# A change to a kernel

A Trainium2 kernel in raw Bass. Each change is traced through the code before it is run; then its result is given, and at the end why.

## The inputs

From the reference program:

~~~python
kernel_name = 'mk_metaformer_d4_conv_nhwc768_r4_ae4983'
~~~

The reference program's inputs, by name, type and shape:

~~~text
x: float32 [4, 16, 16, 192]
L0_conv_qkv_w: float32 [144, 48]
L0_conv_proj_w: float32 [192, 192]
L0_conv_proj_b: float32 [192]
L0_ffn_Wg: float32 [3, 192]
L0_ffn_W1: float32 [3, 192, 768]
L0_ffn_b1: float32 [3, 768]
L0_ffn_W2: float32 [3, 768, 192]
L0_ffn_b2: float32 [3, 192]
L1_conv_w1: complex64 [4, 48, 48]
L1_conv_b1: complex64 [4, 48]
L1_conv_w2: complex64 [4, 48, 48]
L1_conv_b2: complex64 [4, 48]
L1_conv_Wb: float32 [192, 192]
L1_conv_bb: float32 [192]
L1_ffn_w_router: float32 [192, 8]
L1_ffn_wi: float32 [8, 192, 768]
L1_ffn_wo: float32 [8, 768, 192]
L2_conv_w_qkv: float32 [576, 192]
L2_conv_b_qkv: float32 [576]
L2_conv_lora_A: float32 [12, 192]
L2_conv_lora_B: float32 [576, 12]
L2_conv_w_proj: float32 [192, 192]
L2_conv_b_proj: float32 [192]
L2_conv_rel_pos_h: float32 [31, 16]
L2_conv_rel_pos_w: float32 [31, 16]
L2_ffn_Wg: float32 [192, 8]
L2_ffn_W1: float32 [8, 192, 768]
L2_ffn_b1: float32 [8, 768]
L2_ffn_W2: float32 [8, 768, 192]
L2_ffn_b2: float32 [8, 192]
L3_conv_qkv_w: float32 [192, 576]
L3_conv_qkv_b: float32 [576]
L3_conv_FacTu_w: float32 [192, 16]
L3_conv_q_facts_w: float32 [16, 16]
L3_conv_v_facts_w: float32 [16, 16]
L3_conv_FacTv_w: float32 [16, 192]
L3_conv_rel_pos_h: float32 [95, 16]
L3_conv_rel_pos_w: float32 [95, 16]
L3_conv_proj_w: float32 [192, 192]
L3_conv_proj_b: float32 [192]
L3_ffn_Wg: float32 [3, 192]
L3_ffn_W1: float32 [3, 192, 768]
L3_ffn_b1: float32 [3, 768]
L3_ffn_W2: float32 [3, 768, 192]
L3_ffn_b2: float32 [3, 192]
~~~

## The kernel

This version passes the check below. Parts that the changes do not touch are left out, as marked.

~~~python
import itertools
from contextlib import ExitStack
import numpy as np
import concourse.bass as bass
from concourse import mybir
F32 = mybir.dt.float32
F32R = mybir.dt.float32r
I32 = mybir.dt.int32
U32 = mybir.dt.uint32
ALU = mybir.AluOpType
ACT = mybir.ActivationFunctionType
AX_X = mybir.AxisListType.X
# ... lines 13 to 15 left out
HC = 96
# ... lines 17 to 25 left out
FF = 768
FCH = FF // P
# ... lines 28 to 36 left out
DMA = 16
# ... lines 38 to 53 left out
        self.eng, self.sem, self.count, self.base = eng, sem, 0, None
# ... lines 55 to 59 left out
        self.before, self.per, self.count, self.base = self.count, per, 0, i * per + self.count
# ... lines 61 to 63 left out
class Net:
    def __init__(self, nc, ctx, dram):
# ... lines 66 to 83 left out
        self.w1 = sb("w1", [P, 2, 2, FF])
        self.w2 = sb("w2", [P, 2, FCH, D])
        self.b1 = sb("b1", [P, 2, FCH])
        self.b2 = sb("b2", [P, 2, D])
        self.area = sb("area", [P, 2 * FCH * TOK])
        self.hidden = self.area[:, :].rearrange("p (b f t) -> p b f t", b=2, f=FCH)
        self.psum = ctx.enter_context(nc.psum_tensor("psum", [P, 8, 512], F32))
# ... lines 91 to 93 left out
        self.ones = sb("ones", [P, P])
        self.ones_r = sb("ones_r", [P, P], F32R)
        self.shift = sb("shift", [P, 2, 2, 2, P], F32R)
        self.v_stage = sb("v_stage", [P, 2, HEADS, 32])
        self.mix_chan = sb("mix_chan", [P, IMG_TOK])
        self.probs_t = [of.rearrange("p (b k t) -> p b k t", b=2, k=2) for of in (
            self.area[:, 0:4 * IMG_TOK], self.area[:, 4 * IMG_TOK:8 * IMG_TOK], self.x_wide[:, 0, :])]
        self.rel_pick = sb("rel_pick", [2 * SIDE - 1, IMG_TOK])
        self.head_mask = sb("head_mask", [HC, 6])
        self.q_dram = nc.dram_tensor("q_scratch", [2, 2, 3, HC, IMGS, IMG_TOK], F32, kind="Internal").ap()
        self.k_dram = nc.dram_tensor("k_scratch", [2, 2, HC, IMGS, IMG_TOK], F32, kind="Internal").ap()
        self.sorted_dram = nc.dram_tensor("sorted_scratch", [E_MOE * SLOTS_MAX + 2 * TOK, ROW], F32, kind="Internal").ap()
        self.sum_dram = nc.dram_tensor("sum_scratch", [TOK + SLOTS_MAX, D], F32, kind="Internal").ap()
        self.zeros = sb("zeros", [P, 1, ROW])
        self.experts = Experts(self)
        self.onehot_dram = nc.dram_tensor("onehot_scratch", [P, IMG_TOK], F32, kind="Internal").ap()
        self.o_dram = nc.dram_tensor("o_scratch", [IMGS, HEADS, IMG_TOK, HD], F32, kind="Internal").ap()
    def sb(self, name, shape, dt=F32):
        return self.ctx.enter_context(self.nc.sbuf_tensor(name, shape, dt))
    def sem(self, name):
        self.sems.append(self.nc.alloc_semaphore(name))
        return self.sems[-1]
    def recycle_semaphores(self):
        self.nc.clear_and_free_semaphores(self.sems)
        self.nc.all_engine_barrier()
        self.sems = []
class Mixer:
    def __init__(self, net, tag):
        self.tag = tag
        self.local = tag == "l0"
        self.w = net.sb(tag + "_w", [HC, 2, 3 * D])
        self.wp = net.sb(tag + "_wp", [HC, 2, D])
        self.pb = net.sb(tag + "_pb", [P, 1, D])
        if not self.local:
            self.bq = net.sb(tag + "_bq", [HC, 2, 2])
            self.bv = net.sb(tag + "_bv", [P, 1, D])
            self.rel_rows = net.sb(tag + "_rel_rows", [2 * SIDE - 1, 2, HC])
class Preparation:
    def __init__(self, net, l0, l2, l3, near, fourier):
        self.net, self.l2, self.l3 = net, l2, l3
        d, sb = net.dram, net.sb
        self.first_loaded = net.sem("prep_first_loaded")
        self.loaded_second = net.sem("prep_second_loaded")
        self.loaded = net.sem("prep_loaded")
        self.own = net.sem("prep_vector_chain")
        self.lowrank_ps = net.sem("prep_lowrank_psum")
        self.l3_mid = net.sem("prep_l3_mid")
        self.added = net.sem("prep_lowrank_added")
        self.lora_a = sb("lora_a", [12, D])
        self.lora_b = sb("lora_b", [12, 3 * D])
        self.fac_u = sb("fac_u", [16, D])
        self.fac_qv = sb("fac_qv", [16, 2, 16])
        self.fac_v = sb("fac_v", [16, 2, D])
        self.fac_mid = sb("fac_mid", [16, 2, D])
        def weights(m):
            yield m.w[:, :, :], d[m.tag + "_w"].rearrange("(k p) f -> p k f", p=HC)
            yield m.pb[:, :, :], d[m.tag + "_pb"].rearrange("(a u f) -> a u f", a=1, u=1).to_broadcast([P, 1, D])
            if not m.local:
                yield m.bq[:, :, :], d[m.tag + "_b"][0:2 * D].rearrange("(j k p) -> p j k", j=2, p=HC)
                yield m.bv[:, :, :], d[m.tag + "_b"][2 * D:3 * D].rearrange("(a u f) -> a u f", a=1, u=1).to_broadcast([P, 1, D])
                for n, axis in enumerate("hw"):
                    yield m.rel_rows[:, n, :], d[f"{m.tag}_rel_{axis}"]
            yield m.wp[:, :, :], d[m.tag + "_wp"].rearrange("(k p) f -> p k f", p=HC)
        half = TILES // 2
        x = d["x"].rearrange("(t p) c -> p t c", p=P)
        self.first = [(net.x_res[:, half * n:half * (n + 1), :], x[:, half * n:half * (n + 1), :]) for n in range(2)]
        self.first.append((net.ident[:, :], d["ident"]))
        self.second = [*weights(l0), (near.gather[:, :, :], d["near_gather"]), (near.spread[:, :, :], d["near_spread"])]
        self.third = [
            (self.lora_a[:, :], d["lora_a"]), (self.lora_b[:, :], d["lora_bt"]),
            (self.fac_u[:, :], d["fac_ut"]), (self.fac_v[:, :, :], d["fac_v"]),
            (self.fac_qv[:, 0, :], d["fac_qt"]), (self.fac_qv[:, 1, :], d["fac_vt"]),
            (net.rel_pick[:, :], d["rel_pick"]), (net.head_mask[:, :], d["head_mask"]), (net.onehot_dram, d["onehot"]), *weights(l2), *weights(l3), *fourier.loads(d),
        ]
    def low_rank_products(self, pe):
        ps = self.net.psum
        pe.wait_ge(self.loaded, DMA * len(self.third))
        for k in range(2):
            for piece in range(2):
                pe.matmul(ps[0:HC, 1 + 2 * k + piece, 0:288], self.lora_a[:, HC * k:HC * (k + 1)],
# ... lines 174 to 184 stand in the diff
        dve.wait_ge(self.loaded, DMA * len(self.third))
        for k in range(2):
            for piece in range(2):
                dve.wait_ge(done, 2 * k + piece + 1)
                w = self.l2.w[:, k, 288 * piece:288 * (piece + 1)]
                dve.tensor_tensor(w, ps[0:HC, 1 + 2 * k + piece, 0:288], w, ALU.add).then_inc(self.added, 1)
        dve.wait_ge(done, 6)
        for n in range(2):
            dve.tensor_copy(self.fac_mid[:, n, :], ps[0:16, 5, D * n:D * (n + 1)]).then_inc(self.l3_mid, 1)
        for k in range(2):
            for n in range(2):
                dve.wait_ge(done, 8 + 2 * k)
                w = self.l3.w[:, k, 2 * D * n:2 * D * n + D]
                dve.tensor_tensor(w, ps[0:HC, 6 + k, D * n:D * (n + 1)], w, ALU.add).then_inc(self.added, 1)
def load_input(net, near, prep):
    nc = net.nc
    first = DMA * len(prep.first)
    with nc.Block() as block:
        @block.sync
        def _(sp):
            start_loads(net, sp, prep.first[0::2], prep.first_loaded)
            sp.wait_ge(prep.first_loaded, first)
        @block.scalar
        def _(act):
            start_loads(net, act, prep.first[1::2], prep.first_loaded)
        @block.vector
        def _(dve):
            dve.memset(net.eps[:, 0:1], 1e-6)
            dve.memset(net.eps[:, 1:2], 1e-5)
            dve.memset(net.ones[:, :], 1.0)
            dve.memset(net.v_stage[:, :, :, :], 0.0).then_inc(prep.own, 1)
            dve.wait_ge(prep.own, 1)
            dve.memset(net.v_stage[:, :, :, HD:HD + 1], 1.0)
            dve.tensor_copy(net.ones_r[:, :], net.ones[:, :])
        @block.gpsimd
        def _(pool):
            nc.gpsimd.memset(near.padded, 0.0)
def keep_busy(net, pe, products, bank=3):
    for _ in range(products):
        pe.matmul(net.psum[:, bank, 0:P], net.ident[:, :], net.ident[:, :], start=True, stop=True)
BETWEEN_QUARTERS = 4, 6, 3
AFTER_NORM = 3
BEFORE_GATE = 7
BEFORE_COUNT = 14
# ... lines 229 to 235 stand in the diff
class Norm:
    BANKS = (0, 1), (4, 5), (6, 0), (1, 4)
    def __init__(self, net, n, gate=None, split=False):
        tag = f"ln{n}"
        self.net, self.which, self.gate, self.split = net, n % 2, gate, split
        self.warm = n > 0
        if split:
            self.tokens_high = net.sem(tag + "_tokens_high")
        self.x_chan_ready = net.sem(tag + "_x_chan_ready")
        self.gate_ps = net.sem(tag + "_gate_psum")
        self.res_ready = net.sem(tag + "_res_ready")
        self.stats_ready = net.sem(tag + "_stats")
        self.std_ready = net.sem(tag + "_std_ready")
        self.aggregated = net.sem(tag + "_aggregated")
        self.rstd_ready = net.sem(tag + "_rstd_ready")
        self.normed = net.sem(tag + "_normed")
        self.turned = net.sem(tag + "_turned")
    def stats(self, dve, q):
        net = self.net
        for t in (2 * q, 2 * q + 1):
            dve.bn_stats(net.bn[:, t, :], net.x_res[:, t, :]).then_inc(self.stats_ready, 1)
        dve.wait_ge(self.stats_ready, 2 * q + 2)
        for t in (2 * q, 2 * q + 1):
            dve.bn_aggr(net.mean_var[:, t, :], net.bn[:, t, :]).then_inc(self.aggregated, 1)
    def normalise(self, dve, q):
        net = self.net
        dve.wait_ge(self.std_ready, q + 1)
        dve.reciprocal(net.rstd[:, 2 * q:2 * q + 2], net.std[:, 2 * q:2 * q + 2]).then_inc(self.rstd_ready, 1)
        dve.wait_ge(self.rstd_ready, q + 1)
        for t in (2 * q, 2 * q + 1):
            ins = dve.tensor_scalar(net.x_norm[:, t, 0:D], net.x_res[:, t, :], net.mean_var[:, t, 0:1],
                                    net.rstd[:, t:t + 1], ALU.subtract, ALU.mult)
        ins.then_inc(self.normed, 1)
    def vector(self, dve, loaded=None):
        for q in range(-1, PAIRS_OF_TILES):
            if q + 1 < PAIRS_OF_TILES:
                if loaded:
                    dve.wait_ge(loaded[q + 1], DMA)
                self.stats(dve, q + 1)
            if q < 0:
                continue
            self.normalise(dve, q)
    def tensor(self, pe):
        net = self.net
        for q in range(PAIRS_OF_TILES):
            if q > 0 and self.warm:
                keep_busy(net, pe, BETWEEN_QUARTERS[2 if self.gate else self.which])
            pe.wait_ge(self.normed, q + 1)
            if q >= 2:
                pe.wait_ge(self.x_chan_ready, q)
            self.turn(pe, q, self.BANKS[q])
            if self.gate and q > 0:
                self.route(pe, q - 1)
        if self.gate:
            self.route(pe, PAIRS_OF_TILES - 1)
        elif self.warm:
            keep_busy(net, pe, AFTER_NORM)
    def turn(self, pe, q, banks):
        net = self.net
        for half in range(2):
            for k in range(2):
                ins = pe.transpose(net.psum[0:HC, banks[half], P * k:P * (k + 1)],
                                   net.x_norm[:, 2 * q + k, HC * half:HC * (half + 1)], net.ident[:, :])
            ins.then_inc(self.turned, 1)
    def route(self, pe, q):
        net, gate = self.net, self.gate
        if q == 0:
            pe.wait_ge(gate.loaded, DMA * len(gate.loads))
        pe.wait_ge(self.x_chan_ready, 2 * q + 2)
        for t in (2 * q, 2 * q + 1):
            for k in range(2):
                ins = pe.matmul(net.psum[:, 7, E_MOE * t:E_MOE * (t + 1)], net.x_chan[:, k, P * t:P * (t + 1)],
                                gate.w[:, k, :], start=(k == 0), stop=(k == 1))
        if q == PAIRS_OF_TILES - 1:
            ins.then_inc(self.gate_ps, 1)
    def bring_table(self, act):
        act.activation(self.net.table_in[:, :], self.net.eps[:, 0:1], ACT.Sqrt)
    def deviation(self, act, q):
        net = self.net
        act.wait_ge(self.aggregated, 2 * q + 2)
# ... lines 316 to 318 left out
        net = self.net
        for half in range(2):
# ... lines 321 to 332 left out
    def split_high(self, act, q):
        net, tiles = self.net, slice(2 * q, 2 * q + 2)
        act.wait_ge(self.normed, q + 1)
        act.copy(net.experts.high[:, tiles, :], net.x_norm[:, tiles, 0:D]).then_inc(self.tokens_high, 1)
    def split_low(self, dve, q):
        net, tiles = self.net, slice(2 * q, 2 * q + 2)
# ... lines 339 to 341 left out
def layer_norm(net, norm, first=None, start=()):
# ... lines 343 to 360 left out
    with net.nc.allow_non_contiguous_dma(reason="a few bias rows"):
# ... lines 362 to 366 left out
class Parts:
    def __init__(self, net):
        area, flat = net.area, "p b k f -> p (b k f)"
        w1, w2 = (w[0:HC].rearrange(flat) for w in (net.w1[:, :, :, :], net.w2[:, :, :, :]))
# ... lines 371 to 376 left out
        after = 2 * SIDE * HC + 8 * TOK
        self.query = at(0)
        self.rel_values = [at(6), w1[:, 0:2 * TOK].rearrange(wide, h=2)]
# ... lines 380 to 382 left out
        k_high = [last_of_rel, w1[:, 2 * TOK:3 * TOK]]
# ... lines 384 to 389 left out
def attention(net, m):
    nc, ps, tag = net.nc, net.psum, m.tag
    sem = net.sem
# ... lines 393 to 427 left out
        half, (first, last) = piece // 2, PIECES[piece]
# ... lines 429 to 433 left out
        half, (first, last) = piece // 2, PIECES[piece]
# ... lines 435 to 438 left out
    def take_high(act, first, last):
        for kind, half, i, end in units[first:last]:
            at = slice(IMG_TOK * i, IMG_TOK * end)
            act.copy(parts.high[kind][half][:, at], parts.values[kind][half][:, at]).then_inc(high_sb, 1)
    def take_low(dve, first, last):
        for n in range(first, last):
            kind, half, i, end = units[n]
            at = slice(IMG_TOK * i, IMG_TOK * end)
# ... lines 447 to 449 left out
    def project_tensor(pe):
        def channels(j, half, tc, bank):
            for k in range(2):
                ins = pe.matmul(ps[0:HC, bank, :], m.w[:, k, D * j + HC * half:D * j + HC * (half + 1)],
# ... lines 454 to 542 left out
    def group(g):
        return slice(GH * g, GH * (g + 1))
# ... lines 545 to 563 left out
    with nc.Block() as block:
# ... lines 565 to 602 left out
        def _(pe):
# ... lines 604 to 617 left out
            def score(n, s):
                need(pe, exp_done, 2 * (n - 1))
                for b in range(2):
                    pe.wait_ge((shift_by_vector, shift_ready)[b], n + 1)
                    h = 2 * s + b
                    for k in range(2):
                        out = ps[:, 2 + 2 * (s % 2) + b, IMG_TOK * k:IMG_TOK * (k + 1)].rearrange("p (c t) -> p c t", c=2)
                        keys = slice(P * k, P * (k + 1))
# ... lines 626 to 733 left out
        def _(pool):
            def stage_v(i, side):
                need(pool, mixed_ps, i * GROUPS + (side + 2 - GROUPS))
                heads = slice(HEADS // 2 * side, HEADS // 2 * (side + 1))
# ... lines 738 to 770 left out
class Near:
    RING = 4
    def __init__(self, net):
# ... lines 774 to 793 left out
        self.by_vector = net.w1[:, :, :, :].rearrange("p b k f -> p (b k f)").rearrange(each, r=self.RING, s=3)
# ... lines 795 to 797 left out
def window(padded, g, n, dy, first, rows):
# ... lines 799 to 801 left out
    return bass.AP(tensor=of.tensor, offset=of.offset, ap=[list(part), [dil, 3], list(row), list(col)])
def near_attention(net, m, near, prep):
    nc, ps, tag = net.nc, net.psum, m.tag
    sem = net.sem
# ... lines 806 to 818 left out
    JOB_BANKS = 4, 5, 6, 7
    LOGIT_BANKS = (0, 1), (2, 3)
    SPREAD_BANKS = (0, 1), (4, 5)
    VALUE_BANKS = 6, 7
    TOTAL = slice(256, 256 + 3 * QUARTER)
# ... lines 824 to 835 left out
    with nc.Block() as block:
        @block.sync
        def _(sp):
            start_loads(net, sp, prep.third, prep.loaded)
# ... lines 840 to 853 left out
        def _(pe):
# ... lines 855 to 865 left out
            def query_and_keys(job):
                n, g = NEAR_JOBS[job]
                bank = JOB_BANKS[job % 4]
                if job >= 4:
                    pe.wait_ge(product_by_vector, 2 * (job - 4 + 1))
                for kind in range(2):
                    ins = channels(kind, g, n, ps[:, bank, IMG_TOK * kind:IMG_TOK * (kind + 1)])
                ins.then_inc(projected, 1)
            def values(job):
                n, part = value_jobs[job]
                bank = VALUE_BANKS[part]
# ... lines 877 to 880 left out
                for g in (0, 1) if part == 0 else (2,):
                    ins = channels(2, g, n, ps[:, bank, IMG_TOK * (g % 2):IMG_TOK * (g % 2 + 1)])
# ... lines 883 to 970 left out
        def _(act):
            def take_query_and_keys(job):
                n, g = NEAR_JOBS[job]
                bank, dil = JOB_BANKS[job % 4], g + 1
                act.wait_ge(projected, job + 1)
                act.copy(near.query[:, g, n, :], ps[:, bank, 0:IMG_TOK]).then_inc(taken, 1)
                act.copy(near.keys[g][:, n, dil:dil + SIDE, dil:dil + SIDE],
                         ps[:, bank, IMG_TOK:2 * IMG_TOK].rearrange("p (a b) -> p a b", a=SIDE)).then_inc(taken, 1)
            def take_values(job):
                n, part = value_jobs[job]
                bank = VALUE_BANKS[part]
                act.wait_ge(projected, jobs + job + 1)
                for g in (0, 1) if part == 0 else (2,):
                    dil = g + 1
                    act.copy(near.values[g][:, n, dil:dil + SIDE, dil:dil + SIDE],
                             ps[:, bank, IMG_TOK * (g % 2):IMG_TOK * (g % 2 + 1)].rearrange("p (a b) -> p a b", a=SIDE)
# ... lines 987 to 1098 left out
def tile_of(i, k):
    return bass.ds(2 * i + k, 1)
def tiles_of(buf, i):
    return buf[:, bass.ds(2 * i, 2), :]
# ... lines 1103 to 1105 left out
def attention_output(net, m, norm, start=(), mean=None):
# ... lines 1107 to 1173 left out
class Fourier:
    def __init__(self, net):
# ... lines 1176 to 1178 left out
        self.w1 = sb("fourier_w1", [HC, 2, 2, HC])
# ... lines 1180 to 1188 left out
    def loads(self, d):
        return [
            (self.fwd[:, :, :], d["dft_fwd"].rearrange("(k p) f -> p k f", p=P)),
            (self.inv[:, :, :, :], d["dft_inv"]),
            (self.w1[:, :, :, :], d["l1_w1"].rearrange("h r p c -> p h r c")),
# ... lines 1194 to 1200 left out
def fourier_mixer(net, f, before, norm, start=()):
# ... lines 1202 to 1215 left out
    with nc.Block() as block:
# ... lines 1217 to 1221 left out
        def _(pe):
            keep_busy(net, pe, BEFORE_SPECTRUM)
# ... lines 1224 to 1233 left out
            for n in range(8):
# ... lines 1235 to 1237 left out
                pe.matmul(ps[0:HC, n, 0:2 * BINS], f.w1[:, half, 0, :], f.spec[:, n, :, :].rearrange("p r b -> p (r b)"),
                          start=True, stop=False)
                pe.matmul(ps[0:HC, n, 0:2 * BINS], f.w1[:, half, 1, :],
# ... lines 1241 to 1262 left out
                ins.then_inc(out_ps, 1)
            norm.tensor(pe)
        @block.scalar
        def _(act):
            before.bring_table(act)
            for q in range(IMGS + 1):
                if q < IMGS:
                    before.deviation(act, q)
                if q > 0:
                    for n in (2 * q - 2, 2 * q - 1):
                        act.wait_ge(spec_ps, n + 1)
                        act.copy(f.spec[:, n, :, :], ps[0:HC, n, 0:2 * BINS].rearrange(ri, r=2)).then_inc(spec_sb, 1)
            for q in range(IMGS):
                before.take_turned(act, q, (2 * q, 2 * q + 1))
            for n in range(8):
                act.wait_ge(mid_ps, n + 1)
                for r in range(2):
                    act.activation(f.mid[:, n, r, :], ps[0:HC, n, BINS * r:BINS * (r + 1)], ACT.Relu,
                                   bias=f.b1[:, n % 2, r:r + 1]).then_inc(mid_sb, 1)
            norm.scalar(act)
        @block.vector
        def _(dve):
            before.vector(dve)
            dve.tensor_scalar(f.w2[:, :, 0, :], f.w2[:, :, 2, :], -1.0, None, ALU.mult).then_inc(own, 1)
            for n in range(8):
                dve.wait_ge(spec_sb, n + 1)
                dve.tensor_scalar(f.spec_turn[:, n, 0, :], f.spec[:, n, 1, :], -1.0, None,
                                  ALU.mult).then_inc(spec_turned, 1)
                dve.tensor_copy(f.spec_turn[:, n, 1, :], f.spec[:, n, 0, :]).then_inc(spec_turned, 1)
            for n in range(8):
                i, part = n // 2, n % 2
                dve.wait_ge(back_ps, n + 1)
                for half in range(2):
                    ins = dve.tensor_tensor(
                        f.back[:, i, part, :, HC * half:HC * (half + 1)],
                        ps[0:BHALF, n, D * half:D * (half + 1)].rearrange(ri, r=2),
                        f.b2[:, :, HC * half:HC * (half + 1)], ALU.add)
                ins.then_inc(back_sb, 1)
            dve.wait_ge(bias_in, 1)
            for i in range(IMGS):
                dve.wait_ge(out_ps, i + 1)
                res = net.x_res[:, 2 * i:2 * i + 2, :]
                dve.tensor_tensor(res, ps[:, 2 * i, 0:2 * D].rearrange("p (t c) -> p t c", t=2), res,
                                  ALU.add).then_inc(norm.res_ready, 1)
                dve.wait_ge(norm.res_ready, i + 1)
                norm.stats(dve, i)
                if i > 0:
                    norm.normalise(dve, i - 1)
            norm.normalise(dve, 3)
        @block.gpsimd
        def _(pool):
            nc.gpsimd.memset(net.zeros[:, :, :], 0.0).then_inc(zeros_ready, 1)
            nc.gpsimd.wait_ge(zeros_ready, 1)
            every = net.sorted_dram[0:E_MOE * SLOTS_MAX, :].rearrange("(n p) f -> p n f", p=P)
            nc.gpsimd.dma_start(every, net.zeros[:, :, :].to_broadcast([P, E_MOE * SLOTS_MAX // P, ROW])).then_inc(slots_zeroed, DMA)
            nc.gpsimd.dma_start(net.sum_dram[TOK:, :].rearrange("(n p) f -> p n f", p=P),
                                net.zeros[:, :, 0:D].to_broadcast([P, SLOTS_MAX // P, D])).then_inc(slots_zeroed, DMA)
            pool.wait_ge(before.normed, PAIRS_OF_TILES)
            nc.gpsimd.tensor_tensor(net.x_res[:, :, :], net.x_res[:, :, :],
                                    f.bb[:, :, :].to_broadcast([P, TILES, D]), ALU.add).then_inc(bias_in, 1)
            pool.wait_ge(slots_zeroed, 2 * DMA)
def sum_of_image(net, dve, mean, i):
    return dve.tensor_reduce(mean[:, :, i], net.x_chan[:, :, IMG_TOK * i:IMG_TOK * (i + 1)], AX_X, ALU.add)
def top1_feed_forward(net, tag, gate, prep=None, out=None):
    nc, ps, d = net.nc, net.psum, net.dram
    sb, sem = net.sb, net.sem
    NE = IMGS * E_TOP1
    wg = gate.w
    mean = gate.mean
    gate_in = sb(tag + "_gate_in", [HC, 2, IMGS, E_TOP1])
    ones = sb(tag + "_ones", [HC, P])
    logits = sb(tag + "_logits", [P, IMGS, E_TOP1])
    expd = sb(tag + "_expd", [P, IMGS, E_TOP1])
    number = sb(tag + "_number", [P, IMGS, E_TOP1])
    small = sb(tag + "_small", [P, 4, IMGS, 1])
    pick = sb(tag + "_pick", [P, IMGS], I32)
    scratch = net.mixed[:, 0:4, :].rearrange("p (b c) f -> p b c f", b=2)
    own = sem(tag + "_chain")
    gate_ready = sem(tag + "_gate_ready")
    gate_ps = sem(tag + "_gate_psum")
# ... lines 1343 to 1349 stand in the diff
    y_ps = sem(tag + "_y_psum")
    y_added = sem(tag + "_y_added")
    stored = sem(tag + "_stored") if out is not None else None
    w1_d, w2_d, b1_d, b2_d = (d[f"{tag}_{n}"] for n in ("w1", "w2", "b1", "b2"))
    with nc.Block() as block:
        @block.sync
        def _(sp):
# ... lines 1357 to 1363 stand in the diff
                sp.dma_start(net.w2[:, b, :, :], w2_d[bass.ds(e, 1)].rearrange("e (k p) f -> p (e k) f", p=P)).then_inc(second_loaded[b], DMA)
                sp.dma_start(net.b2[:, b, :], b2_d[bass.ds(e, 1)].to_broadcast([P, D])).then_inc(second_loaded[b], DMA)
# ... lines 1366 to 1373 stand in the diff
                    e = load_first(2 * j + b, b)
                    sp.wait_ge(y_added, START + 2 * j + (b - 1))
                    load_second(e, b)
                    if out is not None:
                        store(2 * j + (b - 2))
            if out is not None:
                for i in (IMGS - 2, IMGS - 1):
                    sp.wait_ge(y_added, START + i + 1)
                    store(i)
                sp.wait_ge(stored, DMA * IMGS)
        @block.tensor
        def _(pe):
            keep_busy(net, pe, BEFORE_GATE)
            pe.wait_ge(gate_ready, 1)
            for k in range(2):
                ins = pe.matmul(ps[:, 0, 0:NE], ones[:, :], gate_in[:, k, :, :].rearrange("p i e -> p (i e)"),
                                start=(k == 0), stop=(k == 1))
# ... lines 1391 to 1404 stand in the diff
                                        net.x_chan[:, k, bass.ds(i * IMG_TOK, IMG_TOK)],
                                        start=(k == 0), stop=(k == 1))
                    ins.then_inc(hidden_ps, 1)
            def output_products(i, b):
                pe.wait_ge(hidden_sb, START + i * FCH + FCH)
                pe.wait_ge(y_added, START + (i - b))
                pe.wait_ge(second_loaded[b], (i - b) * DMA + 2 * DMA)
                for c in range(2):
                    for fc in range(FCH):
                        ins = pe.matmul(ps[:, 6 + b, D * c:D * (c + 1)], net.hidden[:, b, fc, P * c:P * (c + 1)],
                                        net.w2[:, b, fc, :], start=(fc == 0), stop=(fc == FCH - 1))
                ins.then_inc(y_ps, 1)
            hidden_products(0, 0)
            with pe.Fori(0, IMGS // 2 - 1) as j:
                for b in range(2):
                    hidden_products(2 * j + (b + 1), 1 - b)
                    output_products(2 * j + b, b)
            hidden_products(IMGS - 1, 1)
            output_products(IMGS - 2, 0)
            output_products(IMGS - 1, 1)
            if prep:
                keep_busy(net, pe, BEHIND_OUTPUT)
        @block.scalar
        def _(act):
            act.wait_ge(diff_ready, 1)
            act.activation(expd[:, :, :], logits[:, :, :], ACT.Exp).then_inc(exp_ready, 1)
# ... lines 1431 to 1437 stand in the diff
                        act.activation(net.hidden[:, b, fc, 0:IMG_TOK],
                                       ps[:, 3 * b + fc // 2, IMG_TOK * (fc % 2):IMG_TOK * (fc % 2 + 1)],
                                       ACT.Gelu, bias=net.b1[:, b, fc:fc + 1]).then_inc(hidden_sb, 1)
        @block.vector
        def _(dve):
            dve.sem_inc(y_added, START)
            chain = Chain(dve, own)
            step = chain.step
            most, total, weight, first = (small[:, n, :, :] for n in range(4))
            each = [P, IMGS, E_TOP1]
            dve.memset(ones[:, :], 1.0)
            for e in range(E_TOP1):
                dve.memset(number[:, :, e:e + 1], float(e - E_TOP1))
            step(sum_of_image(net, dve, mean, IMGS - 1))
            dve.wait_ge(gate.loaded, DMA * len(gate.loads))
            dve.tensor_tensor(gate_in[:, :, :, :], mean.rearrange("p k (i u) -> p k i u", u=1).to_broadcast([HC, 2, IMGS, E_TOP1]),
                              wg.rearrange("p k (u e) -> p k u e", u=1).to_broadcast([HC, 2, IMGS, E_TOP1]),
                              ALU.mult).then_inc(gate_ready, 1)
            dve.wait_ge(gate_ps, 1)
            step(dve.tensor_scalar(logits[:, :, :], ps[:, 0, 0:NE].rearrange("p (i e) -> p i e", i=IMGS),
                                   1.0 / IMG_TOK, None, ALU.mult))
            step(dve.tensor_reduce(most, logits[:, :, :], AX_X, ALU.max))
            dve.tensor_tensor(logits[:, :, :], logits[:, :, :], most.to_broadcast(each), ALU.subtract).then_inc(diff_ready, 1)
            dve.wait_ge(exp_ready, 1)
            step(dve.tensor_reduce(total, expd[:, :, :], AX_X, ALU.add))
            step(dve.reciprocal(weight, total))
            step(dve.scalar_tensor_tensor(out=expd[:, :, :], in0=logits[:, :, :], scalar=0.0, in1=number[:, :, :],
                                          op0=ALU.is_equal, op1=ALU.mult))
            step(dve.tensor_reduce(first, expd[:, :, :], AX_X, ALU.min))
            dve.tensor_scalar(pick[:, :], first.rearrange("p i u -> p (i u)"), float(E_TOP1), None, ALU.add).then_inc(picked, 1)
            if prep:
                prep.low_rank_sums(dve)
            with dve.Fori(0, IMGS // 2) as j:
                chain.enter(j, 2)
                for b in range(2):
                    i = 2 * j + b
                    dve.wait_ge(y_ps, START + i + 1)
                    dve.wait_ge(second_loaded[b], j * (2 * DMA) + 2 * DMA)
                    y = scratch[:, b, :, :]
                    step(dve.tensor_tensor(y, ps[:, 6 + b, 0:2 * D].rearrange("p (c f) -> p c f", c=2),
                                           net.b2[:, b:b + 1, :].to_broadcast([P, 2, D]), ALU.add))
                    res = net.x_res[:, bass.ds(2 * i, 2), :]
                    dve.scalar_tensor_tensor(out=res, in0=y, scalar=small[:, 2, bass.ds(i, 1), 0], in1=res,
                                             op0=ALU.mult, op1=ALU.add).then_inc(y_added, 1)
                chain.leave(IMGS // 2)
class Gate:
    def __init__(self, net, tag, experts):
        d = net.dram
        self.w = net.sb(tag + "_gate_w", [HC, 2, experts])
        self.loaded = net.sem(tag + "_gate_loaded")
        self.loads = [(self.w[:, :, :], d[tag + "_wg"].rearrange("(k p) e -> p k e", p=HC))]
        if experts == E_TOP1:
            self.mean = net.sb(tag + "_mean", [HC, 2, IMGS])
        if experts == E_MOE:
            each = [P, TILES, E_MOE]
            self.base = net.sb(tag + "_base", each)
            spread = CAPACITY if tag == "f1" else SLOTS_MAX
            self.places = net.sb(tag + "_places", [P, 1, spread])
            self.spare = net.sb(tag + "_spare", [P, 2, TILES])
            self.token = net.sb(tag + "_token", [P, TILES])
            self.slot_number = net.sb(tag + "_slot_number", [P, CHUNKS])
            self.loads += [(net.upto[:, 0, :], d["upto"]), (self.token[:, :], d["token"]),
                           (self.slot_number[:, :], d[tag + "_slot_number"]), (self.spare[:, :, :], d[tag + "_spare"]),
                           (self.places[:, :, :], d["places"][0:spread].rearrange("(a u c) -> a u c", a=1, u=1).to_broadcast([P, 1, spread])),
                           (self.base[:, :, :], d[tag + "_base"].rearrange("(a t) e -> a t e", a=1).to_broadcast(each))]
class Experts:
    def __init__(self, net):
        free = net.area.shape[1]
        def cut(rows, n):
            nonlocal free
            free -= n
            assert free >= 0
            return net.area[0:rows, free:free + n]
        self.hidden = cut(P, FCH * SLOTS_MAX).rearrange("p (f s) -> p f s", f=FCH)
        self.y = cut(P, 2 * CHUNKS * D).rearrange("p (b c f) -> p b c f", b=2, c=CHUNKS)
        rest = free
        self.rows = cut(P, 2 * CHUNKS * ROW).rearrange("p (b c f) -> p b c f", b=2, c=CHUNKS)
        spare = net.k_parts[:, :, :].rearrange("p n t -> p (n t)")[:, 3 * SLOTS_MAX:]
        self.high = spare[:, 0:TILES * D].rearrange("p (t f) -> p t f", t=TILES)
        self.low = net.sb("tokens_low", [P, TILES, D], F32R)
# ... lines 1518 to 1533 left out
def moe_feed_forward(net, tag, slots, capacity, gate, norm, following):
    nc, ps, d = net.nc, net.psum, net.dram
    sb, sem, x = net.sb, net.sem, net.experts
# ... lines 1537 to 1543 left out
    logits, expd, number, tmp, kept, before = (
        sb(f"{tag}_{n}", each) for n in ("logits", "expd", "number", "tmp", "kept", "before"))
# ... lines 1546 to 1571 left out
    w1_loaded = [sem(f"{tag}_w1_loaded{b}") for b in range(2)]
# ... lines 1573 to 1590 left out
    last_ps, last_biased, last_sb = (sem(f"{tag}_last_{n}") for n in ("psum", "biased", "sbuf"))
# ... lines 1592 to 1597 left out
    w1_d, w2_d = d[tag + "_w1"], d[tag + "_w2"]
# ... lines 1599 to 1614 left out
    def rows_of(e, k):
# ... lines 1616 to 1618 left out
        every = x.all[0:size, k, e:e + 1, :, :] if isinstance(e, int) else x.all[0:size, k, bass.ds(e, 1), :, :]
# ... lines 1620 to 1626 left out
    with nc.Block() as block:
        @block.sync
        def _(sp):
            def load_w1(e, b):
                for first, size, at, k in ((0, P, 0, 0), (P, D2, 0, 1), (P, D2, D2, 1)):
                    sp.dma_start(net.w1[at:at + size, b, k, :], w1_d[bass.ds(e, 1), first:first + size, :].rearrange(
                        "e p f -> p (e f)")).then_inc(w1_loaded[b], DMA)
            def load_w2(e, b):
                sp.dma_start(net.w2[:, b, :, :], w2_d[bass.ds(e, 1)].rearrange("e (k p) f -> p (e k) f", p=P)).then_inc(w2_loaded[b], DMA)
                if with_bias:
                    sp.dma_start(net.b1[:, b, :], d[tag + "_b1"][bass.ds(e, 1)].rearrange("e p k -> p (e k)")).then_inc(w2_loaded[b], DMA)
                    sp.dma_start(net.b2[:, b, :], d[tag + "_b2"][bass.ds(e, 1)].to_broadcast([P, D])).then_inc(w2_loaded[b], DMA)
            def load_rows(e, b):
                sp.dma_start(x.rows[0:R, b, :, :], sorted_rows[bass.ds(e, 1)].rearrange(chunked, c=CHUNKS)).then_inc(rows_loaded[b], DMA)
# ... lines 1641 to 1665 left out
            for q in range(QUARTERS):
                rows = slice(PER_QUARTER * P * q, PER_QUARTER * P * (q + 1))
# ... lines 1668 to 1670 left out
        def _(pe):
            flat = "p t e -> p (t e)"
            n = TILES * E_MOE
            keep_busy(net, pe, BEFORE_COUNT)
# ... lines 1675 to 1700 left out
            else:
                keep_busy(net, pe, BEFORE_ROUNDS)
# ... lines 1703 to 1720 left out
            def expert(r, e, b, turn_next=True):
                n = job(r, e)
                pe.wait_ge(low_ready, START + n + 1)
                for fc in range(FCH):
                    pe.wait_ge(hidden_sb, HIDDEN_BANKS + n * FCH + fc - (HIDDEN_BANKS - 1))
                    out = ps[:, 2 + (2 * b + fc) % HIDDEN_BANKS, 0:used]
                    w = w1_parts[:, :, P * fc:P * (fc + 1)]
# ... lines 1728 to 1740 left out
                for c in range(CHUNKS):
                    out = products_of_last(c, R) if is_last else ps[0:R, 6 + c // 2, D * (c % 2):D * (c % 2 + 1)]
                    for fc in range(FCH):
                        if c == 0:
                            pe.wait_ge(hidden_sb, HIDDEN_BANKS + n * FCH + (fc + 1))
                        ins = pe.matmul(out, x.hidden[:, fc, R * c:R * (c + 1)],
                                        net.w2[:, b, fc, :], start=(fc == 0), stop=(fc == FCH - 1))
# ... lines 1748 to 1753 left out
            def one_round(r):
                turn_next = capacity is None
                first = 0
                if turn_next:
                    keep_busy(net, pe, BEFORE_MARKS)
                    pick_rows(r, 0)
                    keep_busy(net, pe, BEFORE_EXPERT)
# ... lines 1761 to 1768 left out
            keep_busy(net, pe, BEHIND_EXPERTS[1 if capacity is None else 0])
            norm.tensor(pe)
        @block.scalar
        def _(act):
# ... lines 1773 to 1775 left out
            def high_w1(r, e, b):
                act.wait_ge(w1_loaded[b], pair(r, e, b) * (W1_LOADS * DMA) + W1_LOADS * DMA)
                act.copy(w1_parts[:, 0:3:2, :], net.w1[:, b, :, :]).then_inc(high_ready, 1)
# ... lines 1779 to 1794 left out
            def expert(r, e, b):
# ... lines 1796 to 1798 left out
                for fc in range(FCH):
                    act.wait_ge(hidden_ps, n * FCH + (fc + 1))
                    act.activation(x.hidden[:, fc, 0:used], ps[:, 2 + (2 * b + fc) % HIDDEN_BANKS, 0:used], ACT.Relu,
                                   bias=net.b1[:, b, fc:fc + 1] if with_bias else 0.0).then_inc(hidden_sb, 1)
# ... lines 1803 to 1815 left out
        def _(dve):
# ... lines 1817 to 1829 left out
            def first_of(chosen, distance, least):
                step(dve.scalar_tensor_tensor(out=T, in0=distance, scalar=0.0, in1=N, op0=ALU.is_equal, op1=ALU.mult))
                step(dve.tensor_reduce(least, T, AX_X, ALU.min))
                step(dve.tensor_tensor(chosen, N, least.to_broadcast(each), ALU.is_equal))
            def low_w1(r, e, b):
                dve.wait_ge(high_ready, 2 * job(r, e) + 1)
                dve.tensor_tensor(w1_parts[:, 1:4:2, :], net.w1[:, b, :, :], w1_parts[:, 0:3:2, :], ALU.subtract)
# ... lines 1837 to 1919 left out
            if capacity is None:
                for k, chosen in enumerate((A, B)):
                    for n, value in enumerate((counts[k], base[:, :, :])):
                        ins = dve.tensor_tensor(products[:, n, k, :, :], chosen, value, ALU.mult)
# ... lines 1924 to 1934 left out
            def know_rows(r, e, b):
                dve.wait_ge(added, BEFORE + job(r, e) - 1)
                one = slice(e, e + 1) if isinstance(e, int) else bass.ds(e, 1)
# ... lines 1938 to 1942 left out
                weight = slice(D + 1 + e, D + 2 + e) if isinstance(e, int) else bass.ds(e + (D + 1), 1)
# ... lines 1944 to 1948 left out
            def results(r, e, b):
# ... lines 1950 to 1953 left out
                for bank, chunks in ((6, 2), (7, CHUNKS - 2)):
                    first = 2 * (bank - 6)
                    dve.wait_ge(y_ps, START + 2 * job(r, e) + (bank - 5))
                    y = x.y[0:R, b, first:first + chunks, :]
                    sums = ps[0:R, bank, 0:chunks * D].rearrange("p (c f) -> p c f", c=chunks)
                    if with_bias:
                        dve.tensor_tensor(y, sums, net.b2[0:R, b:b + 1, :].to_broadcast([R, chunks, D]), ALU.add).then_inc(bias_added, 1)
                        dve.wait_ge(bias_added, 2 * job(r, e) + (bank - 5))
# ... lines 1962 to 2022 left out
        def _(pool):
            def add_rows(r, e, b):
                is_last = isinstance(e, int) and e == E_MOE - 1
                for c, size in enumerate(sizes):
# ... lines 2027 to 2032 left out
                    pool.indirect_dma_start(net.sum_dram[:, :], bass.IndirectOffsetOnAxis(ap=row_index[0:size, b, c:c + 1], axis=0),
# ... lines 2034 to 2036 left out
            def one_round(r):
                if capacity is None:
                    pool.wait_ge(rows_picked, r + 1)
                    pool.sem_inc(round_begun, 1)
                    for t in range(TILES):
                        for k in range(2):
                            pool.indirect_dma_start(net.sorted_dram[:, :], bass.IndirectOffsetOnAxis(ap=to_row[:, k, t:t + 1], axis=0),
# ... lines 2044 to 2049 left out
def metaformer(nc, dram, out):
    with ExitStack() as ctx:
        net = Net(nc, ctx, dram)
# ... lines 2053 to 2055 left out
        prep = Preparation(net, l0, l2, l3, near, fourier)
        load_input(net, near, prep)
        norm = Norm(net, 0)
        layer_norm(net, norm, first=(prep.second, prep.loaded_second), start=[(prep.second, prep.loaded_second)])
        near_attention(net, l0, near, prep)
        norm, gate = Norm(net, 1), Gate(net, "f0", E_TOP1)
        attention_output(net, l0, norm, [(gate.loads, gate.loaded)], gate.mean)
        top1_feed_forward(net, "f0", gate, prep)
# ... lines 2064 to 2120 left out
def laid_out(inp):
# ... lines 2122 to 2140 left out
    for n in (1, 2):
        w = a[f"L1_conv_w{n}"].view(np.float32).reshape(NB, BS, BS, 2)
        pairs = np.zeros((2, 2, HC, HC), np.float32)
        for b in range(NB):
            at = slice(BS * (b % 2), BS * (b % 2 + 1))
# ... lines 2146 to 2151 left out
    for tag, name in (("f0", "L0_ffn_"), ("f2", "L2_ffn_"), ("f3", "L3_ffn_")):
        out[tag + "_w1"], out[tag + "_w2"] = a[name + "W1"], a[name + "W2"]
        out[tag + "_b1"] = a[name + "b1"].reshape(-1, FCH, P).transpose(0, 2, 1)
# ... lines 2155 to 2171 left out
~~~

## The check

Each version is built for the chip and then run in the instruction-level simulator with its race detector on. The run must end, and the outputs must be finite and agree with the reference within bounds. A version can fail by a data race, a semaphore race, a deadlock, NaN or inf, wrong values, a read of memory that it has not written, or a refusal by the build. The simulator fills memory that was never written with NaN and refuses most reads of bytes that still belong to an earlier tile.

## Change 1, to the kernel above

~~~diff
--- before.py
+++ after.py
@@ -174,11 +174,13 @@
                           self.lora_b[:, 288 * piece:288 * (piece + 1)], start=True, stop=True).then_inc(self.lowrank_ps, 1)
         for n in range(2):
             pe.matmul(ps[0:16, 5, D * n:D * (n + 1)], self.fac_qv[:, n, :], self.fac_v[:, n, :], start=True, stop=True).then_inc(self.lowrank_ps, 1)
+        keep_busy(self.net, pe, AMONG_LOW_RANK, bank=7)
         pe.wait_ge(self.l3_mid, 2)
         for k in range(2):
             for n in range(2):
                 pe.matmul(ps[0:HC, 6 + k, D * n:D * (n + 1)], self.fac_u[:, HC * k:HC * (k + 1)], self.fac_mid[:, n, :],
                           start=True, stop=True).then_inc(self.lowrank_ps, 1)
+        keep_busy(self.net, pe, AMONG_LOW_RANK, bank=0)
         pe.wait_ge(self.added, 8)
     def low_rank_sums(self, dve):
         ps, done = self.net.psum, self.lowrank_ps
@@ -229,7 +231,8 @@
 BEFORE_ROUNDS = 9
 BEFORE_MARKS = 17
 BEFORE_EXPERT = 8
-BEFORE_WEIGHTS = 14, 34
+BEFORE_WEIGHTS = 27
+AMONG_LOW_RANK = 4
 BEHIND_OUTPUT = 7
 BEFORE_SPECTRUM = 14
 BEHIND_EXPERTS = 37, 40
@@ -1343,7 +1346,8 @@
     diff_ready = sem(tag + "_diff_ready")
     exp_ready = sem(tag + "_exp_ready")
     picked = sem(tag + "_picked")
-    first_loaded = [sem(f"{tag}_w1_loaded{b}") for b in range(2)]
+    half_loaded = [[sem(f"{tag}_w1_half{half}_loaded{b}") for b in range(2)] for half in range(2)]
+    first_loaded = [sem(f"{tag}_b1_loaded{b}") for b in range(2)]
     second_loaded = [sem(f"{tag}_w2_loaded{b}") for b in range(2)]
     hidden_ps = sem(tag + "_hidden_psum")
     hidden_sb = sem(tag + "_hidden_sbuf")
@@ -1357,7 +1361,10 @@
             sp.wait_ge(picked, 1)
             def load_first(i, b):
                 e = sp.value_load(pick[0:1, bass.ds(i, 1)], min_val=0, max_val=E_TOP1 - 1)
-                sp.dma_start(net.w1[0:HC, b, :, :], w1_d[bass.ds(e, 1)].rearrange("e (k p) f -> p (e k) f", p=HC)).then_inc(first_loaded[b], DMA)
+                for half in range(2):
+                    columns = slice(FF // 2 * half, FF // 2 * (half + 1))
+                    sp.dma_start(net.w1[0:HC, b, :, columns], w1_d[bass.ds(e, 1)].rearrange(
+                        "e (k p) f -> p (e k) f", p=HC)[:, :, columns]).then_inc(half_loaded[half][b], DMA)
                 sp.dma_start(net.b1[:, b, :], b1_d[bass.ds(e, 1)].rearrange("e p k -> p (e k)")).then_inc(first_loaded[b], DMA)
                 return e
             def load_second(e, b):
@@ -1366,8 +1373,9 @@
             def store(i):
                 sp.dma_start(out.rearrange("(i t p) c -> i p t c", i=IMGS, p=P)[bass.ds(i, 1)].rearrange("i p t c -> p (i t) c"),
                              net.x_res[:, bass.ds(2 * i, 2), :]).then_inc(stored, DMA)
+            chosen = [load_first(b, b) for b in range(2)]
             for b in range(2):
-                load_second(load_first(b, b), b)
+                load_second(chosen[b], b)
             with sp.Fori(1, IMGS // 2) as j:
                 for b in range(2):
                     sp.wait_ge(hidden_sb, START + j * (2 * FCH) + (b - 1) * FCH)
@@ -1391,14 +1399,16 @@
             ins.then_inc(gate_ps, 1)
             if prep:
                 prep.low_rank_products(pe)
-            keep_busy(net, pe, BEFORE_WEIGHTS[0 if prep else 1])
+            else:
+                keep_busy(net, pe, BEFORE_WEIGHTS)
             pe.sem_inc(y_ps, START)
             pe.wait_ge(diff_ready, 1)
             def hidden_products(i, b):
-                pe.wait_ge(first_loaded[b], (i - b) * DMA + 2 * DMA)
                 if not isinstance(i, int) or i >= 1:
                     pe.wait_ge(hidden_sb, START + (i - 1) * FCH)
                 for fc in range(FCH):
+                    if fc % (FCH // 2) == 0:
+                        pe.wait_ge(half_loaded[fc // (FCH // 2)][b], (i - b) * (DMA // 2) + DMA)
                     for k in range(2):
                         ins = pe.matmul(ps[:, 3 * b + fc // 2, IMG_TOK * (fc % 2):IMG_TOK * (fc % 2 + 1)],
                                         net.w1[0:HC, b, k, P * fc:P * (fc + 1)],
@@ -1431,7 +1441,7 @@
             act.sem_inc(hidden_sb, START)
             with act.Fori(0, IMGS // 2) as j:
                 for b in range(2):
-                    act.wait_ge(first_loaded[b], j * (2 * DMA) + 2 * DMA)
+                    act.wait_ge(first_loaded[b], j * DMA + DMA)
                     act.wait_ge(y_ps, START + j * 2)
                     for fc in range(FCH):
                         act.wait_ge(hidden_ps, j * (2 * FCH) + (FCH * b + fc // 2 * 2 + 2))
~~~

### Trace

1. Hunks, in order.
 - `low_rank_products`: adds `keep_busy(..., AMONG_LOW_RANK, bank=7)` before the `l3_mid` wait and `bank=0` after the l3 products. Touches PSUM banks 7 and 0, columns 0:128.
 - Constants: `BEFORE_WEIGHTS` becomes the integer 27; `AMONG_LOW_RANK = 4` is new.
 - Semaphores: `half_loaded[half][b]` (four) are new; `first_loaded[b]` is renamed and now counts only b1.
 - `load_first`: w1 is loaded by two column halves on `half_loaded`, b1 on `first_loaded`.
 - SP prologue: both `load_first` calls precede both `load_second` calls.
 - PE: `keep_busy(BEFORE_WEIGHTS)` runs only without `prep`; `hidden_products` waits per half at fc 0 and 3.
 - ACT: waits `first_loaded[b]` at `j * DMA + DMA`.

2. Bank 7 filler. It writes `ps[:, 7, 0:128]` from `net.ident`, loaded in the first block. Does anything read bank 7 then? In this block DVE reads bank 0 (logits), 1 to 4 (l2 sums), 5 (`fac_mid`), 6 and 7 (l3 sums, after `done` reaches 8 or 10, and y after `y_ps`). The l3 products come after the filler in PE order. The Trainium skill states that matmuls start and complete in program order, so `lowrank_ps` reaching 10 follows the filler. The filler carries no increment, so the counts remain 4, 6, 8, 10. Each l3 product has `start=True` and overwrites its columns with nothing left to accumulate. Bank 7 is closed by `dve.wait_ge(done, 8 + 2 * k)`.

3. Bank 0 filler. Can it collide with the DVE read `ps[:, 0, 0:NE]` of the gate logits? PE reaches it only after `pe.wait_ge(self.l3_mid, 2)`. Those increments come from `fac_mid` copies in `prep.low_rank_sums(dve)`, which DVE runs after the logits read, after `dve.wait_ge(exp_ready, 1)`, and after the pick. `exp_ready` itself depends on ACT having waited for `diff_ready`, raised by an instruction that uses those logits. So the read is finished. While the filler runs DVE is on banks 6 and 7 only, and ACT has no PSUM access before `hidden_ps`. The next writer of bank 0 is `hidden_products(0, 0)`, also PE, with a fresh start. No conflict.

4. Removal of the prep filler on bank 3. It contained no wait. `pe.wait_ge(self.added, 8)` stays last in `low_rank_products`, and `pe.wait_ge(diff_ready, 1)` follows. Hidden products of image 0 use banks 0, 1, 2; of image 1 banks 3, 4, 5. The low-rank reads of banks 1 to 4 are covered by `added` at 8 (four l2 sums plus four l3 sums). Bank 5 was read by the `fac_mid` copies, covered by `l3_mid`. Without prep, `keep_busy(net, pe, BEFORE_WEIGHTS)` receives 27 as an integer, which `range` accepts. The one printed indexed use is the replaced one; left-out lines cannot be inspected.

5. Shapes of the halves. FF = 768, so columns are 0:384 and 384:768. The destination `net.w1[0:HC, b, :, columns]` is [96, 2, 384]. The source after the rearrange is [96, 2, 768], sliced to [96, 2, 384], with 1536-byte runs. The new slice is static and sits on the last dimension of a pattern with a register offset, so it adds only a constant offset. P × 3 = 384, so fc 0 to 2 read half 0 and fc 3 to 5 read half 1, matching `fc // (FCH // 2)`. Together the halves cover all columns; rows 96 and above are not read here.

6. Wait values on `half_loaded`, IMGS = 4 (norm uses pairs of tiles and `normalise(dve, 3)`). Each load adds 16 to each half's semaphore of that b. `(i - b) * 8 + 16` gives: i=0, b=0: 16; loop j=0: i=1, b=1: 16; i=2, b=0: 32; last call i=3, b=1: 32. Load counts per b are one then two, so 16 then 32. They match.

7. Can an increment of a second load meet the first load's wait? In the SP loop, j=1, b=0 first waits `hidden_sb` at START + 12 - 6 = START + 6, all six activations of image 0. Each needed `hidden_ps`, and the products at fc 0 and fc 3 had waited for both halves. So both first DMAs landed and both PE waits passed before the second is issued. For b=1 the wait is START + 12, the same argument for image 1. One DMA is in flight per half semaphore. The same chain protects w1 from overwriting before PE has read it.

8. b1 on ACT. `first_loaded[b]` gets 16 per load: j=0 waits 16, j=1 waits 32. Before, two DMAs shared it at 32 per load. PE no longer waits on it, but PE does not read b1. The second b1 load follows START + 6 or START + 12 on `hidden_sb`, which is raised on completion of the activations reading the old b1. ACT no longer sees w1's DMA directly, but reaches it through PE's `hidden_ps`, so SP's overwrite remains ordered.

9. SP prologue. `chosen` holds two values from `value_load`. Does the second load spoil the first? The Python list keeps two distinct returned values; the loop body too carries `e` past a wait. `load_second(chosen[b], b)` uses the matching b. `second_loaded[b]` still gets 32 per image, as `output_products` and DVE expect. Could the reorder block anything? No wait lies between these issues, and PE needs w1 of image 0 and 1 before w2.

10. Moved wait in `hidden_products`: `hidden_sb` at START + (i-1)·6 now precedes the load waits. For i=2 that is START + 6, images 0's activations, which need only `hidden_ps`, b1 and `y_ps`. SP's load of image 2 needs the same START + 6, not anything of PE's later. No cycle. At fc=3 PE waits on half 1, while ACT waits for the pair in bank 1; half 1 is issued without waiting on ACT's activations of that image.

11. Block end. Every half increment is awaited by PE up to 32 and every b1 increment by ACT, so none is pending at recycling. Four more semaphores per call go through `net.sem`; the total of live ones cannot be formed from the printed lines.

12. The riskiest access is the bank 0 filler against the logits read, closed by `pe.wait_ge(self.l3_mid, 2)`. The next is the split w1 load, closed by the wait at fc 0 and fc 3. The remaining doubt is the semaphore total and builder acceptance of the sliced source. The forecast is that the version should pass.

Verdict before the run: it passes the check (chance of passing: 90 in 100).

### Result

The version passed the check. It also gave the right result on a Trainium2 chip.

## Why change 1 passed

A near version failed with a data race:

~~~text
PsumBankConflict: PSUM bank conflict (core 0): DVE READ(psum) and the earlier PE WRITE(psum) both use PSUM bank 3, partitions 0-31, and nothing orders them: the earlier instruction is PE instruction #307 and engine DVE is only synchronized with PE instructions through #300.
Prior Instruction I-1232 :  PE Matmult out=[dt.float32@psum_set+1536:[[4096, 128], [1, 128]]] in=[dt.float32@ident_set:[[128, 128], [1, 128]], dt.float32@ident_set:[[128, 128], [1, 128]]] start_tensor_calc=True stop_tensor_calc=True tile_size=(128, 128) tile_position=(0, 0) 
[cut]
~~~

From that version to this one:

~~~diff
--- before.py
+++ after.py
@@ -175,5 +175,5 @@
         for n in range(2):
             pe.matmul(ps[0:16, 5, D * n:D * (n + 1)], self.fac_qv[:, n, :], self.fac_v[:, n, :], start=True, stop=True).then_inc(self.lowrank_ps, 1)
-        keep_busy(self.net, pe, AMONG_LOW_RANK)
+        keep_busy(self.net, pe, AMONG_LOW_RANK, bank=7)
         pe.wait_ge(self.l3_mid, 2)
         for k in range(2):
~~~

The place most easily broken is the first new filler in `low_rank_products`. It has no increment and runs before `pe.wait_ge(self.l3_mid, 2)`, so DVE may still be adding the l2 products from banks 1 to 4. The argument `bank=7` keeps it right. DVE's first bank 7 read in these sums waits `dve.wait_ge(done, 8 + 2 * k)` with k = 1, that is 10, and the last l3 product is issued after the filler. The Trainium skill says matmuls complete in program order.

The near version omitted the argument, so `keep_busy` used its default `bank=3`. That bank holds the product with k = 1, piece = 0 (1 + 2·1 + 0), which DVE reads after `done` reaches 3. The fourth l2 product, the two `fac_mid` products and the filler all come later on PE. The message reports a bank 3 DVE read ordered only through PE #300, against a PE write at #307 with `ident` for both operands. The filler as the writer is pinned by the only differing line; that the read is this l2 sum is likely. The rule, from the message and the Trainium skill, is that two engines must not use one PSUM bank and quadrant unordered.

The second filler, on bank 0, follows the `l3_mid` wait, hence the logits read.

The trace in hindsight. The forecast was right. Step 2 decided it: it listed DVE's banks and closed bank 7 with the wait at 10. Step 12 weighted the bank 0 filler as riskiest; the near run shows the earlier filler, before the `l3_mid` wait, is the delicate one. The pass settles step 11's semaphore total and the builder's acceptance of the sliced w1 source. Step 4 left possible unseen uses of the constant open; the build raised none. The chip run gave the right result as well.

To carry over. When a filler matmul without an increment is added between products and their consumers, list which banks the other engine may still be reading at that point, including the filler's default bank, and find the wait that orders each.
